# Two transformer layers with linear attention, softmax attention and mixture of experts

A Trainium2 kernel in raw Bass, and a series of changes to it. Each change is traced through the code, then its result is given.

The kernel is written as one program per engine (sp, pool, act, dve and pe), and semaphores order those programs. The first layer runs over four chunks of 512 tokens: pe transposes normalised rows into PS[0] and PS[1], act and dve split them into high and low fp16 parts, and pe projects keys, queries and values into PS[2] to PS[5]. act and dve form the features, dve scans running sums, pool forms numerator and denominator products, and dve divides them; PS[6] and PS[7] carry the gate and the output projection. The second layer projects queries, keys and values again, runs softmax attention by tiles, sorts tokens by expert and scatters their rows to blocks for the experts. Counts such as `proj`, `relus`, `v_read`, `xth`, `xtl`, `outT` and `gate_mid` order every reuse of a bank or buffer.

## The inputs

The reference program's inputs, by name, type and shape:

~~~text
L0_attn_x: float32 [1, 2048, 256]
L0_attn_W_qkv: float32 [768, 256]
L0_attn_W_out: float32 [256, 256]
L0_ffn_weight: float32 [256, 256]
L0_ffn_bias: float32 [256]
L1_attn_qkv_w: float32 [768, 256]
L1_attn_qkv_b: float32 [768]
L1_attn_out_w: float32 [256, 256]
L1_attn_out_b: float32 [256]
L1_attn_alibi_slopes: float32 [16]
L1_ffn_gate_w: float32 [8, 256]
L1_ffn_gate_b: float32 [8]
L1_ffn_w1: float32 [8, 512, 256]
L1_ffn_b1: float32 [8, 512]
L1_ffn_w2: float32 [8, 256, 256]
L1_ffn_b2: float32 [8, 256]
~~~

## The kernel

This version passes the check below. Parts that the changes do not touch are left out, as marked.

~~~python
from contextlib import ExitStack
import concourse.bass as bass
from concourse import mybir
F32, F16, BF16, I32 = mybir.dt.float32, mybir.dt.float16, mybir.dt.bfloat16, mybir.dt.int32
ALU = mybir.AluOpType
ACT = mybir.ActivationFunctionType
AX = mybir.AxisListType
P = 128
S, D = 2048, 256
H, HD = 16, 16
KK = D // P
NT = S // P
CH = 512
NC = S // CH
TC = CH // P
E, I = 8, 256
WS = 16.0
LN_EPS = 1e-5
L0_EPS = 1e-9
POS = 6
STORES = (((0, 2, 0), (0, 1, 2)), ((0, 1, 0), (0, 2, 1)))
PART_DMAS = 2
HALF_ROWS = P // 2
ROWS = POS + 3 * HD
ROWS_A = slice(0, ROWS)
ROWS_B = slice(HALF_ROWS, HALF_ROWS + ROWS + 3)
ROWS_MAX = slice(HALF_ROWS + ROWS, HALF_ROWS + ROWS + 3)
ROWS8 = POS * H // 2
SCORE, UNIT = 16.0, 1024.0
ORDER = (0, 1, 2, 3)
PAIRS = H // 2
BROWS = (3 * D + E) // 8
TILES = [2 * TC * (a + 1) for a in ORDER]
OFF = [sum(TILES[:s]) for s in range(NC)]
PER_PAIR = sum(TILES)
TOTAL = PAIRS * PER_PAIR
QUADS = 4
RING = 8
LEAD = 44
LAG = 3
WIDE = 44
SLOTS = 256
BLOCKS = (2 * S + E * (SLOTS - 1)) // SLOTS
FIRST_BLOCK, EVERY = 92, 20
def chunk_end(m):
    return PER_PAIR * (m // NC) + OFF[m % NC] + TILES[m % NC]
def ends_of(tile):
    c = [m for m in range(NC) if OFF[m] + TILES[m] == tile % PER_PAIR + 1]
    return NC * (tile // PER_PAIR) + c[0] if c else None
def place_a(tile):
    p, k = divmod(tile, PER_PAIR)
    c = max(c for c in range(NC) if OFF[c] <= k)
    j, k = divmod(k - OFF[c], TC * (ORDER[c] + 1))
    return p, c, j, k // (ORDER[c] + 1), k % (ORDER[c] + 1)
def place_b(tile):
    p, k = divmod(tile, PER_PAIR)
    c = max(c for c in range(NC) if OFF[c] <= k)
    g, k = divmod(k - OFF[c], QUADS)
    return p, c, k // 2, 2 * g + k % 2
TURN_AT = {chunk_end(m) - 1 + (17, 17, 11, 5)[m] if m < NC else chunk_end(m) - 1 + 5: m for m in range(NC * PAIRS)}
HEADS_AT = {chunk_end(m) - 1 + LEAD + 11: m for m in range(NC * PAIRS)}
BLOCK_AT = {FIRST_BLOCK + EVERY * b: b for b in range(BLOCKS)}
DOWN_AT = {n + 18: b for n, b in BLOCK_AT.items()}
FETCH_AT = {n - 20: b for n, b in BLOCK_AT.items()}
STORE_AT = {n + 1: b for n, b in DOWN_AT.items()}
STEPS = TOTAL + LEAD
END_PAIRS = [2 * c + r for c in ORDER for r in range(2)]
MARKED, GAP, PLACED, EXPERTS_KNOWN, SORTED = 3, 8, 21, 24, 28
END_AT = {650: 0, 655: 1, 661: 2, 665: 3, 675: 4, 679: 5}
ADD_AT = {TOTAL - 10 + 3 * n: t
          for n, t in enumerate([2 * q + r for q in END_PAIRS for r in range(2)])}
GATHERS = NT
GATHER_AT = {PER_PAIR * (PAIRS - 1) + 4 + 4 * n: n for n in range(NT)}
VALUES_AT = {PER_PAIR * p + LEAD + LAG + 3: p for p in range(1, PAIRS - 1)}
BANK7 = sorted([(n, 0, m) for n, m in TURN_AT.items()] + [(n, 1, m) for n, m in HEADS_AT.items()]
               + [(n, 2, b) for n, b in DOWN_AT.items()])
def ds(start, size):
    return bass.ds(start, size)
def build(nc, x, w_qkv0, w_out0, w_ffn, b_ffn, w_qkv1, b_qk1, b_v1, w_out1, b_out1, slopes, pos_rows, pick,
          masks, ident, table, gate_w, gate_b, w1, b1, w2, b2, out):
    ctx = ExitStack()
    with ctx:
        def sb(name, shape, dt=F32):
            return ctx.enter_context(nc.sbuf_tensor(name, shape, dt))
        def sem(name):
            return ctx.enter_context(nc.semaphore(name))
        XO = sb("XO", [P, NT, D])
        ACC = sb("ACC", [P, NT, D])
        XT = sb("XT", [P, 2, KK, S], F16)
        W1 = sb("W1", [P, 2, E * 1024], F16)
        W1H, W1L = W1[:, 0, :], W1[:, 1, :]
        WB = sb("WB", [P, 2, 2048])
        VV = sb("VV", [P, NT, D])
        OPS = sb("OPS", [P, 4, 2, S], F16)
        PR = sb("PR", [P, RING + 1, CH])
        YT = sb("YT", [P, 2, KK, CH])
        U = sb("U", [P, 2, CH])
        VS = sb("VS", [P, 4, NT, HD + 1])
        WO1 = sb("WO1", [P, KK, D])
        POSR = sb("POSR", [ROWS8, 2, S], F16)
        PICK = sb("PICK", [ROWS8, 2, 4])
        SLB = sb("SLB", [ROWS8, 2])
        SLR = sb("SLR", [ROWS8, 2])
        SLP = sb("SLP", [ROWS8, 3, 2], F16)
        SCL = sb("SCL", [ROWS8, 2, 2])
        MASK = sb("MASK", [P, 6, P], BF16)
        IDN = sb("IDN", [P, P])
        MV = sb("MV", [P, NT, 2])
        BST = sb("BST", [P, TC, 6])
        RSTD = sb("RSTD", [P, NT])
        VEPS = sb("VEPS", [P, NT])
        HALF = sb("HALF", [P, NT])
        ONES = sb("ONES", [P, 1])
        ZERO = sb("ZERO", [P, P], BF16)
        NIL = sb("NIL", [P, 1])
        TINY = sb("TINY", [P, 1])
        ONEB = sb("ONEB", [P, CH], BF16)
        NAUGHT = PR[:, RING, :].bitcast(F16)[:, 0:2 * D]
        BRW = sb("BRW", [BROWS, 8])
        BRR = sb("BRR", [BROWS, 2, 8])
        BRP = sb("BRP", [BROWS, 3, 8], BF16)
        BROW = sb("BROW", [3, 3 * D + E], BF16)
        BQK = sb("BQK", [P, 4])
        CAR = sb("CAR", [P, 4, 1])
        TG = sb("TG", [P, 2, 2, CH])
        PM = sb("PM", [P, 2, 2, TC, NC])
        NM = sb("NM", [P, 2, 2, TC])
        NR = sb("NR", [P, 2, 2, 2, TC])
        NP = sb("NP", [P, 2, 2, 3, TC], BF16)
        MT = sb("MT", [24, 2, P], F16)
        UNITS = sb("UNITS", [3, P], F16)
        RC = sb("RC", [P, 2, TC, 2])
        HS = sb("HS", [P, 2, TC, 2, HD + 1])
        GW = sb("GW", [P, KK, E])
        LG = sb("LG", [P, NT, E])
        TOP = sb("TOP", [P, 4, NT])
        WTS = sb("WTS", [P, 2, NT])
        HOT = sb("HOT", [P, E, NT], BF16)
        SLOT = sb("SLOT", [P, 2, NT], I32)
        EXPERT = sb("EXPERT", [P, 24], I32)
        B1 = sb("B1", [P, E, 2, 2])
        B1S = sb("B1S", [P, E, 3, 2])
        BB = sb("BB", [P, 2, 3, 2])
        ops32 = OPS[:, :, :, :].rearrange("p a b s -> p (a b s)").bitcast(F32)
        EX = ops32[:, 0:2048].rearrange("p (m n) -> p m n", m=4)
        RE = ops32[:, 2048:4096].rearrange("p (m n) -> p m n", m=4)
        PH = ops32[:, 4096:6144].rearrange("p (m n) -> p m n", m=4)
        KV = ops32[:, 6144:7168].rearrange("p (m n) -> p m n", m=2)
        KC = ops32[:, 7168:8192].rearrange("p (m n) -> p m n", m=2)
        pr32 = PR[:, :, :].rearrange("p r n -> p (r n)")
        STG = pr32[:, 2560:4608]
        NUM = pr32[:, 0:1024].rearrange("p (m n) -> p m n", m=2)
        DEN = pr32[:, 1024:2048].rearrange("p (m n) -> p m n", m=2)
        yt32 = YT[:, :, :, :].rearrange("p a b n -> p (a b n)")
        w2flat = WB[:, :, :].rearrange("p b n -> p (b n)")
        XTH, XTL = XT[:, 0], XT[:, 1]
        TH, GT = TG[:, 0], TG[:, 1]
        WQG = 3 * D + E
        WQH = w2flat[:, 0:WQG].bitcast(F16).rearrange("p (k n) -> p k n", k=KK)
        u32 = U[:, :, :].rearrange("p a n -> p (a n)")
        RT = u32[:, 0:512].rearrange("p (a t e) -> p a t e", a=4, t=NT)
        RUN = u32[:, 512:640]
        PLACE = u32[:, 640:768]
        FULL = u32[:, 768:960].rearrange("p (b e) -> p b e", b=24)
        NBLK, UPTO, BASE = u32[:, 960:968], u32[:, 968:976], u32[:, 976:984]
        FSLOT = u32[:, 984:1016].rearrange("p (a t) -> p a t", a=2)
        WQL = w2flat[:, WQG:2 * WQG].bitcast(F16).rearrange("p (k n) -> p k n", k=KK)
        TAB = pr32[:, S + D:S + D + E * NT + 8 + 24 + E * E]
        TQ = YT[:, 0]
        KVC = YT[:, 0]
        XN = ACC
        xt16 = XT[:, :, :, :].rearrange("p a k s -> p (a k s)")
        xt32 = xt16.bitcast(F32)
        YB = xt32[:, 0:1024].rearrange("p (b n) -> p b n", b=2)
        B2B = xt32[:, 3584:4096].rearrange("p (b d) -> p b d", b=2)
        GB = W1[:, :, :].rearrange("p a n -> p (a n)").bitcast(F32).rearrange("p (g a d) -> p g a d", g=GATHERS, a=2)
        W1B = [WB[:, b, 0:1024].bitcast(F16).rearrange("p (j n) -> p j n", j=2) for b in range(2)]
        W2B = [WB[:, b, 1024:1536].rearrange("p (f d) -> p f d", f=KK) for b in range(2)]
        XB = [WB[:, b, 1536:2048].bitcast(F16).rearrange("p (j k n) -> p j k n", j=2, k=KK) for b in range(2)]
# ... lines 180 to 183 left out
        FH = vv32[:, 1536:1792].bitcast(F16).rearrange("p (k n) -> p k n", k=KK)
        FL = vv32[:, 1792:2048].bitcast(F16).rearrange("p (k n) -> p k n", k=KK)
        WO0 = vv32[:, 2048:2560].rearrange("p (k n) -> p k n", k=KK)
        WF = vv32[:, 2560:3072].rearrange("p (k n) -> p k n", k=KK)
        QF = vv32[:, 3072:3584].rearrange("p (k n) -> p k n", k=KK)
        NF = vv32[:, 3584:4096].rearrange("p (k n) -> p k n", k=KK)
        RAW = [W1H[:, (E - 2) * 1024:].bitcast(F32), W1L[:, (E - 2) * 1024:].bitcast(F32)]
        STG3 = STG[:, 0:KK * 3 * D].rearrange("p (k n) -> p k n", k=KK)
        RAW_LAST = [STG[:, 0:1024], STG[:, 1024:2048]]
        QP = [part.bitcast(F16).rearrange("p (m j n) -> p m j n", m=2, j=2)[:, m] for part in
              (w2flat[:, 2 * WQG:2 * WQG + 1024], TG[:, :, :, :].rearrange("p a b n -> p (a b n)")[:, 0:1024])
              for m in range(2)]
        RIVAL = u32[:, 512:768].rearrange("p (t e f) -> p t e f", t=TC, e=E)
        EQUAL = u32[:, 768:1024].rearrange("p (t e f) -> p t e f", t=TC, e=E)
        PROWS = [w2flat[0:ROWS8, 2 * WQG + 1024 * n:2 * WQG + 1024 * n + 1024].bitcast(F16) for n in range(2)]
        parts = nc.dram_tensor("qk_parts", (2, 3, D, S), F16, kind="Internal").ap()
        bias_rows = nc.dram_tensor("bias_rows", (3, 3 * D + E), BF16, kind="Internal").ap()
        all_rows = nc.dram_tensor("position_rows", (2, ROWS8, 2, S), F16, kind="Internal").ap()
        x_rows = nc.dram_tensor("x_rows", (SLOTS * BLOCKS, 2 * D), F16, kind="Internal").ap()
        y_rows = nc.dram_tensor("y_rows", (SLOTS * BLOCKS, D), F32, kind="Internal").ap()
        x1_dram = nc.dram_tensor("x1_rows", (P, NT, D), F32, kind="Internal").ap()
        PS = [ctx.enter_context(nc.psum_tensor(f"bank{i}", [P, CH], F32)) for i in range(8)]
        MTP = PS[7][0:6 * TC, 256:256 + P // 2].bitcast(BF16)
# ... lines 207 to 267 left out
        def wait(eng, semaphore, count):
            if not (isinstance(count, int) and count <= 0):
                eng.wait_ge(semaphore, count)
        def raw_of(e):
            return (RAW_LAST if e >= E - 2 else RAW)[e % 2]
        def end_banks(n):
            return (PS[0], PS[1]) if n % 2 else (PS[5], PS[6])
# ... lines 275 to 281 left out
        def _(sp):
            def fetch_experts(q):
                for half in range(2):
                    e = 2 * q + half
                    sp.dma_start(raw_of(e), w1[:, 1024 * e:1024 * e + 1024]).then_inc(
                        (last_in if e >= E - 2 else raw_in)[half], 16)
# ... lines 288 to 313 left out
            def load_rows(h, half, done):
                base = HALF_ROWS * half
                sp.dma_start(OPS[base:base + POS, h % 4, :, :],
                             all_rows[h // 8, POS * (h % 8):POS * (h % 8) + POS, :, :]).then_inc(done, 16)
            def load_parts(h, half, cols, done):
                base = HALF_ROWS * half
                for side in range(2):
                    sp.dma_start(OPS[base + POS:base + ROWS, h % 4, side, cols],
                                 parts[side, :, HD * h:HD * h + HD, cols]).then_inc(done, 16)
            def load(h):
                for half in range(2):
                    load_rows(h, half, opa_in[h // 2 % 2])
                    load_parts(h, half, slice(0, S), opa_in[h // 2 % 2])
            sp.wait_ge(rows_kept[0], 32)
            sp.wait_ge(rows_kept[1], 32)
            sp.wait_ge(phi_q, 2 * NC)
            sp.wait_ge(scan_kv, 2 * NC)
            sp.wait_ge(numden, 2 * NC)
            for h in range(2):
                load_rows(h, 0, rows_in)
# ... lines 334 to 376 left out
            def store_block(b):
                sp.wait_ge(ye_copied, b + 1)
                sp.dma_start(y_rows[SLOTS * b:SLOTS * b + SLOTS, :].rearrange("(q p) d -> p q d", p=P),
                             YB[:, b % 2, :].rearrange("p (q d) -> p q d", d=D)).then_inc(y_stored[b % 2], 16)
# ... lines 381 to 400 left out
        def _(pool):
# ... lines 402 to 414 left out
            def rstd(k, tiles):
                pool.wait_ge(var_eps, k)
                pool.tensor_tensor(RSTD[:, tiles], VEPS[:, tiles], HALF[:, 0:TC], ALU.pow).then_inc(rstd_done, 1)
            pool.wait_ge(memset_done, 11)
            for c in range(NC):
                rstd(c + 1, slice(TC * c, TC * c + TC))
            def front(c):
                for m in range(2):
                    wait(pool, phi_q, 2 * c + m + 1)
                    wait(pool, scan_k, 2 * c + m + 1)
                    wait(pool, outT, 2 * c)
                    pool.tensor_tensor(DEN[:, m, :], PH[:, 2 + m, :], KC[:, m, :], ALU.mult).then_inc(nd2, 1)
                    wait(pool, scan_kv, 2 * c + m + 1)
                    pool.tensor_tensor(NUM[:, m, :], PH[:, 2 + m, :], KVC[:, m, :], ALU.mult).then_inc(numden, 1)
            def back(c):
                for r in range(2):
                    wait(pool, gate_mid, 2 * c + r + 1)
                    xs = XO[:, ds(TC * c + 2 * r, 2), :].rearrange("p t d -> p (t d)")
                    pool.tensor_tensor(xs, xs, GT[:, r, :], ALU.add).then_inc(x1_add, 1)
                if c:
                    rstd(NC + c, ds(TC * c - TC, TC))
            front(0)
            for c in range(NC - 1):
                front(c + 1)
                back(c)
            back(NC - 1)
            rstd(2 * NC, ds(TC * (NC - 1), TC))
            def head_values(h):
                pool.tensor_copy(VS[:, h % 4, :, 0:HD], VV[:, :, HD * h:HD * h + HD]).then_inc(vs_ready, 1)
            nought = NIL[:, 0:1].unsqueeze(1).broadcast_to([P, 2, TC])
            def maxima(m):
                par = m % 2
                pool.wait_ge(row_max, m + 1)
                pool.tensor_tensor(NP[:, par, :, 0, :], NM[:, par, :, :], nought, ALU.add).then_inc(max_part, 1)
                pool.wait_ge(max_part, 5 * m + 1)
                pool.tensor_tensor(NR[:, par, 0, :, :], NM[:, par, :, :], NP[:, par, :, 0, :], ALU.subtract).then_inc(max_part, 1)
                pool.wait_ge(max_part, 5 * m + 2)
                pool.tensor_tensor(NP[:, par, :, 1, :], NR[:, par, 0, :, :], nought, ALU.add).then_inc(max_part, 1)
                pool.wait_ge(max_part, 5 * m + 3)
                pool.tensor_tensor(NR[:, par, 1, :, :], NR[:, par, 0, :, :], NP[:, par, :, 1, :], ALU.subtract).then_inc(max_part, 1)
                pool.wait_ge(max_part, 5 * m + 4)
                pool.tensor_tensor(NP[:, par, :, 2, :], NR[:, par, 1, :, :], nought, ALU.add).then_inc(max_part, 1)
# ... lines 457 to 460 left out
            head_values(3)
            def scatter(tiles):
                for t in tiles:
                    pool.wait_ge(xr_low, t // 2 + 1)
                    for a in range(2):
                        pool.indirect_dma_start(
                            out=x_rows, out_offset=bass.IndirectOffsetOnAxis(ap=SLOT[:, a, t:t + 1], axis=0),
                            in_=XT[:, t % TC // 2, t % 2, CH * (t // TC):CH * (t // TC) + CH], in_offset=None).then_inc(x_scattered, 16)
# ... lines 469 to 477 left out
            pool.wait_ge(sorting, PLACED)
            pool.wait_ge(rows_zero, 16 * (SLOTS * BLOCKS // P // 2))
            scatter(range(0, 3))
            maxima(0)
            scatter(range(3, 6))
            maxima(1)
            scatter(range(6, 11))
            maxima(2)
            scatter(range(11, NT))
            for n in range(chunk_end(2), STEPS):
                ended = ends_of(n) if n < TOTAL else None
                if ended is not None:
                    maxima(ended)
                if n in VALUES_AT:
                    p = VALUES_AT[n]
                    pool.wait_ge(pv_done, PER_PAIR // QUADS * p)
# ... lines 494 to 497 left out
            pool.wait_ge(x1_in, 16)
            for n, pair in enumerate(END_PAIRS):
                pool.wait_ge(fin_b, n + 1)
                xs = ops32[:, CH * pair:CH * pair + CH]
                pool.tensor_tensor(xs, xs, GT[:, n % 2, :], ALU.add).then_inc(fin_x, 1)
        @block.scalar
        def _(act):
            act.dma_start(STG[:, 0:1536], w_qkv0.rearrange("p k n -> p (k n)")).then_inc(w_in0, 16)
            act.dma_start(IDN[:, :], ident).then_inc(const_in, 16)
            for n, bias in enumerate((b_ffn, b_out1, b_v1, gate_b)):
                rows = slice(D // 8 * n, min(D // 8 * n + D // 8, BROWS))
                act.dma_start(BRW[rows, :], bias.rearrange("o (p n) -> (o p) n", n=8)).then_inc(brow_in, 16)
            act.dma_start(WF[:, :, :], w_ffn).then_inc(w_ffn_in, 16)
# ... lines 511 to 517 left out
            act.wait_ge(w_in0, 16)
            act.activation(W0H[:, :, :].rearrange("p k n -> p (k n)"), STG[:, 0:1536], ACT.Copy, scale=WS).then_inc(w0h, 1)
            def high(c, k0):
                for k in range(KK):
                    wait(act, xt_ps, k0 + KK * c + k + 1)
                    act.activation(XTH[:, k, ds(CH * c, CH)], PS[k][:, :], ACT.Copy).then_inc(xth, 1)
            def front(c):
                if c == 0:
                    high(0, 0)
                if c == 2:
                    act.wait_ge(w_q1_in, 16)
                    act.activation(WQH[:, :, 0:3 * D], STG3, ACT.Copy, scale=WS).then_inc(wq1h, 1)
                    act.wait_ge(small_in, 16 * 6)
                    act.activation(WQH[:, :, 3 * D:], GW[:, :, :], ACT.Copy, scale=WS).then_inc(wq1h, 1)
                    high_parts(0)
                if c == 3:
                    position_rows(0)
                for n, (m, t) in enumerate(((0, 0), (1, 1), (2, 2), (3, 3))):
                    wait(act, proj, 6 * c + t + 1)
                    wait(act, phi_k if m < 2 else phi_q, 2 * c)
                    bank = PS[2 + t % 4]
                    act.activation(EX[:, m, :], bank[:, :], ACT.Exp, scale=1 / WS)
                    act.activation(RE[:, m, :], bank[:, :], ACT.Relu, scale=1 / WS).then_inc(relus, 1)
            def back(c):
                for r in range(2):
                    wait(act, z_ps, 2 * c + r + 1)
                    if c:
                        wait(act, x1_add, 2 * c - 1 + r)
                    act.activation(GT[:, r, :], PS[6 + r][:, :], ACT.Silu).then_inc(z_read, 1)
            def first_reciprocal(c):
                if c == 0:
                    act.wait_ge(memset_done, 11)
                for m in range(2):
                    act.wait_ge(nd2, 2 * c + m + 1)
                    if c:
                        act.wait_ge(rcp, 4 * c - 2 + 2 * m)
                    act.activation(U[:, m, :], DEN[:, m, :], ACT.Ln, bias=TINY[:, 0:1]).then_inc(rcp_log, 1)
                for m in range(2):
                    act.wait_ge(rcp_log, 2 * c + m + 1)
                    act.activation(U[:, m, :], U[:, m, :], ACT.Exp, scale=-1.0).then_inc(rcp_first, 1)
            def position_rows(eight):
                act.wait_ge(scl, 6)
                act.wait_ge(cast_in, 32)
                for side in range(2):
                    wait(act, rows_kept[side], 16 * eight)
                    act.activation(PROWS[side], POSR[:, side, :], ACT.Copy, scale=SCL[:, side, eight:eight + 1])\
                        .then_inc(rows_made, 1)
            def high_parts(q):
                for e in (2 * q, 2 * q + 1):
                    act.wait_ge(last_in[e % 2] if e >= E - 2 else raw_in[e % 2], 16 if e >= E - 2 else 16 * q + 16)
                    act.activation(W1H[:, 1024 * e:1024 * e + 1024], raw_of(e), ACT.Copy, scale=WS).then_inc(w1h_done, 1)
            front(0)
            for k in range(KK):
                act.wait_ge(ffn_t, k + 1)
                act.activation(FH[:, k, :], PS[6 + k][:, 0:D], ACT.Copy).then_inc(ffn_h, 1)
            high(1, 0)
            first_reciprocal(0)
            for c in range(NC - 1):
                front(c + 1)
                back(c)
                if c + 2 < NC:
                    high(c + 2, 0)
                first_reciprocal(c + 1)
            position_rows(1)
            back(NC - 1)
            high(0, KK * NC)
            act.wait_ge(phi_q, 2 * NC)
            act.wait_ge(scan_kv, 2 * NC)
            act.wait_ge(numden, 2 * NC)
            act.wait_ge(outT, 2 * NC)
            def values(c, tiles):
                for t in tiles:
                    tile = TC * c + t
                    bank = PS[6 + tile % 2]
                    act.wait_ge(v_ps, tile + 1)
                    act.activation(VV[:, tile, :], bank[:, 0:D], ACT.Copy, scale=1 / WS).then_inc(v_copied, 1)
                    act.activation(LG[:, tile, :], bank[:, D:D + E], ACT.Copy, scale=1 / WS).then_inc(lg_copied, 1)
            def part(m, j):
                scale = 1 / WS if m < 2 else SCORE * HD ** -0.5 / WS
                return act.activation(QP[m][:, j, :], PS[2 + m][:, :], ACT.Identity, scale=scale, bias=BQK[:, m:m + 1])
            def rows_high(c):
                act.wait_ge(v_ps, TC * c + TC)
                for r in range(2):
                    act.activation(XT[:, r, :, CH * c:CH * c + D], XN[:, TC * c + 2 * r:TC * c + 2 * r + 2, :],
                                   ACT.Copy).then_inc(xr_high, 1)
            act.wait_ge(gsplit, 1)
            for c in range(NC):
                if c == NC - 1:
                    values(c, range(TC))
                for m in range(4):
                    act.wait_ge(qk_ps, 4 * c + m + 1)
                    wait(act, parts_out[m], 16 * PART_DMAS * c)
                    if c == 0 and m == 0:
                        act.wait_ge(rows_kept[0], 32)
                        act.wait_ge(rows_kept[1], 32)
                    if c == 0 and m == 2:
                        act.wait_ge(x1_add, 2 * NC)
                    part(m, 0).then_inc(qk_p0, 1)
                if c + 1 < NC:
                    high(c + 1, KK * NC)
                if c:
                    rows_high(c - 1)
# ... lines 620 to 628 left out
            def gate_tanh(b, f):
                half = slice(SLOTS * f, SLOTS * f + SLOTS)
                act.wait_ge(up_ps, 4 * b + 2 * f + 2)
                if f == 0:
                    act.wait_ge(block_in[b % 2], 80 * (b // 2 + 1))
                    if b >= 2:
                        act.wait_ge(y_ready, 2 * b - 2)
                act.activation(TH[:, b % 2, half], PS[5][:, 0:SLOTS], ACT.Tanh, scale=0.851 / WS,
                               bias=BB[:, b % 2, 2, f:f + 1]).then_inc(gate_th, 1)
            def gate_linear(b, f):
                half = slice(SLOTS * f, SLOTS * f + SLOTS)
                act.activation(GT[:, b % 2, half], PS[5][:, 0:SLOTS], ACT.Identity,
                               bias=BB[:, b % 2, 0, f:f + 1]).then_inc(gate_read, 1)
            act.wait_ge(sorting, GAP)
            act.activation(TOP[:, 3, :], TOP[:, 2, :], ACT.Exp).then_inc(expd, 1)
            def max_rows(m):
                act.wait_ge(mt_ps, m + 1)
                if m >= 2:
                    act.wait_ge(mrow[(m - 2) % NC], 32 * ((m - 2) // NC + 1))
                act.activation(MT[:, m % 2, :], MTP, ACT.Copy, scale=1 / UNIT).then_inc(mt_copied, 1)
# ... lines 649 to 654 left out
            def chunk_out(m):
                act.wait_ge(pv_done, chunk_end(m) // QUADS)
                if m >= 2:
                    act.wait_ge(o_ps, m - 1)
# ... lines 659 to 699 left out
        def _(dve):
            def norm_stats(c, k0):
# ... lines 702 to 708 left out
                dve.tensor_scalar(VEPS[:, ds(TC * c, TC)], MV[:, ds(TC * c, TC), 1:2].rearrange("p a d -> p (a d)"),
                                  LN_EPS, None, ALU.add).then_inc(var_eps, 1)
            def norm_apply(c, k0):
                dve.wait_ge(rstd_done, k0 + c + 1)
                if k0:
                    dve.wait_ge(xt_ps, KK * (c + 1))
                for t in range(TC):
                    dve.tensor_scalar(XN[:, TC * c + t, :],
                                      XO[:, ds(TC * c + t, 1), :].rearrange("p a d -> p (a d)"),
                                      MV[:, ds(TC * c + t, 1), 0:1].rearrange("p a d -> p (a d)"),
                                      RSTD[:, ds(TC * c + t, 1)], ALU.subtract, ALU.mult).then_inc(xn, 1)
            def low(c, k0):
                for k in range(KK):
                    wait(dve, xth, k0 + KK * c + k + 1)
                    dve.tensor_tensor(XTL[:, k, ds(CH * c, CH)], PS[k][:, :], XTH[:, k, ds(CH * c, CH)],
                                      ALU.subtract).then_inc(xtl, 1)
            def split_biases():
                dve.wait_ge(brow_in, 16 * 4)
                dve.tensor_scalar(BRW[D // 4:, :], BRW[D // 4:, :], WS, None, ALU.mult).then_inc(bias_part, 1)
                dve.wait_ge(bias_part, 1)
                dve.tensor_copy(BRP[:, 0, :], BRW[:, :]).then_inc(bias_part, 1)
# ... lines 730 to 737 left out
            for c in range(NC):
                dve.wait_ge(x_in[c], 16)
                norm_stats(c, 0)
                if c == 0:
                    norm_apply(0, 0)
                    dve.wait_ge(w0h, 1)
                    dve.scalar_tensor_tensor(W0L[:, :, :].rearrange("p k n -> p (k n)"), STG[:, 0:1536], WS,
                                             W0H[:, :, :].rearrange("p k n -> p (k n)"),
                                             ALU.mult, ALU.subtract).then_inc(w0l, 1)
                    low(0, 0)
                    dve.wait_ge(w_ffn_in, 16)
                    dve.tensor_reduce(TOP[:, 0, 0:KK], WF[:, :, :], AX.X, ALU.add, apply_absolute_value=True)\
                        .then_inc(ffn_thr, 1)
                    dve.wait_ge(ffn_thr, 1)
# ... lines 752 to 767 left out
            dve.wait_ge(memset_done, 11)
            def ternary_low():
                for k in range(KK):
                    dve.wait_ge(ffn_h, k + 1)
                    dve.tensor_tensor(FL[:, k, :], PS[6 + k][:, 0:D], FH[:, k, :], ALU.subtract).then_inc(ffn_split, 1)
            def split_next_weights():
                dve.wait_ge(wq1h, 2)
                dve.scalar_tensor_tensor(WQL[:, :, 0:3 * D], STG3, WS, WQH[:, :, 0:3 * D], ALU.mult, ALU.subtract).then_inc(wq1l, 1)
                dve.wait_ge(small_in, 16 * 6)
                dve.scalar_tensor_tensor(WQL[:, :, 3 * D:], GW[:, :, :], WS, WQH[:, :, 3 * D:], ALU.mult, ALU.subtract).then_inc(wq1l, 1)
                dve.tensor_scalar(BQK[:, 2:4], BQK[:, 2:4], SCORE * HD ** -0.5, None, ALU.mult).then_inc(gsplit, 1)
            def front(c, more):
                if c >= 2:
                    gated(c - 2)
                if more:
                    norm_apply(c + 1, 0)
                if c == 1:
                    ternary_low()
                    prepare()
                if c == 2:
                    split_next_weights()
                for m in range(2):
                    wait(dve, relus, 4 * c + m + 1)
                    wait(dve, nd2, 2 * c)
                    dve.scalar_tensor_tensor(PH[:, m, :], EX[:, m, :], 1.0, RE[:, m, :], ALU.min, ALU.add)\
                        .then_inc(phi_k, 1)
                    wait(dve, phi_k, 2 * c + m + 1)
                    wait(dve, scan_k, 2 * c)
                    dve.tensor_tensor_scan(KC[:, m, :], ONES[:, 0:1].broadcast_to([P, CH]), PH[:, m, :],
                                           KC[:, m, CH - 1:CH] if c else CAR[:, m, :], ALU.mult, ALU.add)\
                        .then_inc(scan_k, 1)
                if more and c == 0:
                    low(c + 1, 0)
                for m in range(2):
                    dve.wait_ge(relus, 4 * c + m + 3)
                    wait(dve, numden, 2 * c)
                    dve.scalar_tensor_tensor(PH[:, 2 + m, :], EX[:, 2 + m, :], 1.0, RE[:, 2 + m, :], ALU.min, ALU.add)\
                        .then_inc(phi_q, 1)
                for m in range(2):
                    wait(dve, proj, 6 * c + 5 + m)
                    dve.scalar_tensor_tensor(KV[:, m, :], PS[2 + m][:, :], 1 / WS, PH[:, m, :], ALU.mult, ALU.mult)\
                        .then_inc(v_read, 1)
                    wait(dve, v_read, 2 * c + m + 1)
                    wait(dve, numden, 2 * c)
                    wait(dve, scan_kv, 2 * c)
                    dve.tensor_tensor_scan(KVC[:, m, :], ONES[:, 0:1].broadcast_to([P, CH]), KV[:, m, :],
                                           KVC[:, m, CH - 1:CH] if c else CAR[:, 2 + m, :], ALU.mult, ALU.add)\
                        .then_inc(scan_kv, 1)
                if more and c:
                    low(c + 1, 0)
            def back(c):
                for m in range(2):
                    dve.wait_ge(rcp_first, 2 * c + m + 1)
                    dve.scalar_tensor_tensor(DEN[:, m, :], DEN[:, m, :], L0_EPS, U[:, m, :], ALU.add, ALU.mult).then_inc(rcp, 1)
                    dve.wait_ge(rcp, 4 * c + 2 * m + 1)
                    dve.scalar_tensor_tensor(DEN[:, m, :], DEN[:, m, :], 2.0, U[:, m, :], ALU.subtract, ALU.mult).then_inc(rcp, 1)
                    dve.wait_ge(rcp, 4 * c + 2 * m + 2)
                    wait(dve, numden, 2 * c + m + 1)
                    wait(dve, s_ps, 2 * c)
                    dve.scalar_tensor_tensor(OT0[:, m, :], NUM[:, m, :], -1.0, DEN[:, m, :], ALU.mult, ALU.mult).then_inc(outT, 1)
            def gated(c):
                for r in range(2):
                    wait(dve, z_read, 2 * c + r + 1)
                    wait(dve, s_ps, 2 * c + r + 1)
                    dve.scalar_tensor_tensor(GT[:, r, :], PS[6 + r][:, :], HD ** -0.5, GT[:, r, :], ALU.mult, ALU.mult)\
                        .then_inc(gate_mid, 1)
            def next_stats(c):
                wait(dve, x1_add, 2 * c + 2)
                norm_stats(c, NC)
            def prepare():
                dve.wait_ge(small_in, 16 * 6)
                dve.tensor_scalar(SLP[:, 0, :], SLB[:, :], UNIT, None, ALU.mult).then_inc(slope_part, 1)
                dve.wait_ge(slope_part, 1)
                dve.scalar_tensor_tensor(SLR[:, :], SLB[:, :], UNIT, SLP[:, 0, :], ALU.mult, ALU.subtract).then_inc(slope_part, 1)
                dve.wait_ge(slope_part, 2)
                dve.tensor_copy(SLP[:, 1, :], SLR[:, :]).then_inc(slope_part, 1)
                dve.wait_ge(slope_part, 3)
                dve.tensor_tensor(SLR[:, :], SLR[:, :], SLP[:, 1, :], ALU.subtract).then_inc(slope_part, 1)
                dve.wait_ge(slope_part, 4)
                dve.tensor_copy(SLP[:, 2, :], SLR[:, :]).then_inc(slope_part, 1)
                dve.wait_ge(slope_part, 5)
                for side in range(2):
                    dve.tensor_scalar(SCL[:, side, :], SLP[:, 0, :], PICK[:, side, 0:1], PICK[:, side, 3:4],
                                      ALU.mult, ALU.add).then_inc(scl, 1)
                for j in (1, 2):
                    for side in range(2):
                        dve.wait_ge(scl, 2 * j)
                        dve.scalar_tensor_tensor(SCL[:, side, :], SLP[:, j, :], PICK[:, side, j:j + 1], SCL[:, side, :],
                                                 ALU.mult, ALU.add).then_inc(scl, 1)
            for c in range(NC):
                front(c, c + 1 < NC)
                if c >= 2:
                    next_stats(c - 2)
                back(c)
            norm_apply(0, NC)
            gated(NC - 2)
            next_stats(NC - 2)
            low(0, KK * NC)
            gated(NC - 1)
            next_stats(NC - 1)
            def scale_biases():
                dve.tensor_scalar(B1S[:, :, 0, :], B1[:, :, 0, :], WS, None, ALU.mult).then_inc(b1_prep, 1)
                dve.tensor_scalar(B1S[:, :, 2, :], B1[:, :, 0, :], 0.851, None, ALU.mult).then_inc(b1_prep, 1)
                dve.tensor_scalar(B1S[:, :, 1, :], B1[:, :, 1, :], 1.0, WS, ALU.add, ALU.mult).then_inc(b1_prep, 1)
            RANK, TMP, FIRST, SECOND = RT[:, 0], RT[:, 1], RT[:, 2], RT[:, 3]
            def rank(c, k):
# ... lines 874 to 876 left out
                lower = TAB[:, E * NT + 32:].rearrange("p (e f) -> p e f", e=E).unsqueeze(1).broadcast_to([P, TC, E, E])
                if c == 0 and k == 0:
                    dve.wait_ge(table_in, 16)
                if k == 0:
                    dve.wait_ge(lg_copied, TC * c + TC)
                wait(dve, ranked, 5 * c + k)
                if k == 0:
                    ins = dve.tensor_tensor(RIVAL, other, own, ALU.is_gt)
                elif k == 1:
                    ins = dve.tensor_tensor(EQUAL, other, own, ALU.is_equal)
                elif k == 2:
                    ins = dve.tensor_tensor(EQUAL, EQUAL, lower, ALU.mult)
                elif k == 3:
                    ins = dve.tensor_tensor(RIVAL, RIVAL, EQUAL, ALU.add)
                else:
# ... lines 892 to 898 left out
            def low_parts(q):
                for e in (2 * q, 2 * q + 1):
                    dve.wait_ge(w1h_done, e + 1)
                    dve.scalar_tensor_tensor(W1L[:, 1024 * e:1024 * e + 1024], raw_of(e), WS,
                                             W1H[:, 1024 * e:1024 * e + 1024], ALU.mult, ALU.subtract).then_inc(w1l_done, 1)
            norm_apply(1, NC)
            for c in range(NC):
                low_parts(c)
                if c + 1 < NC:
                    low(c + 1, KK * NC)
                if c + 2 < NC:
                    norm_apply(c + 2, NC)
                if c == 0:
                    scale_biases()
                elif c + 1 < NC:
                    rows_low(c - 1)
                if c:
# ... lines 916 to 1018 left out
            def row_maxima(m):
                a = ORDER[m % NC]
                dve.wait_ge(a_reduced, chunk_end(m))
                if m >= 2:
                    dve.wait_ge(mt_ps, m - 1)
# ... lines 1024 to 1026 left out
            def gather_groups(m):
                dve.wait_ge(o_ps, m + 1)
                dve.tensor_reduce(HS[:, m % 2], groups[:, :, :, 0:HD + 1, :], AX.X, ALU.add).then_inc(o_summed, 1)
            def inverse(m):
                dve.wait_ge(o_summed, m + 1)
                dve.reciprocal(RC[:, m % 2, :, :], HS[:, m % 2, :, :, HD:HD + 1].rearrange("p q j c -> p q (j c)")).then_inc(o_rc, 1)
# ... lines 1033 to 1091 left out
        def _(pe):
            mm = pe.matmul
            def transposes(c, k0):
                pe.wait_ge(xn, TC * (k0 + c) + TC)
                for k in range(KK):
# ... lines 1097 to 1100 left out
                    last.then_inc(xt_ps, 1)
            def pairs(out, weight, data, weight_first, last=True, first=True):
                for k in range(KK):
                    for j, (wp, dp) in enumerate(((0, 0), (1, 0), (0, 1))):
                        w, d = weight[wp](k), data[dp](k)
                        done = mm(out, w if weight_first else d, d if weight_first else w,
                                  start=first and k == 0 and j == 0, stop=last and k == KK - 1 and j == 2)
                return done
            def x_cols(c):
                return [lambda k: XTH[:, k, ds(CH * c, CH)], lambda k: XTL[:, k, ds(CH * c, CH)]]
            def x_tile(c, t):
                return [lambda k: XTH[:, k, ds(CH * c + P * t, P)], lambda k: XTL[:, k, ds(CH * c + P * t, P)]]
            def front(c):
                wait(pe, xth, KK * c + KK)
                wait(pe, xtl, KK * c + KK)
                for t, m in enumerate((2, 3, 0, 1, 4, 5)):
                    if t < 2:
                        wait(pe, v_read, 2 * c)
                    elif t < 4:
                        wait(pe, relus, 4 * c)
                    else:
                        wait(pe, relus, 4 * c + t - 3)
                    cols = slice(P * m, P * m + P)
                    pairs(PS[2 + t % 4][:, :], [lambda k: W0H[:, k, cols], lambda k: W0L[:, k, cols]],
                          x_cols(c), True).then_inc(proj, 1)
            def back(c):
                for r in range(2):
                    if c:
                        wait(pe, gate_mid, 2 * c - 1 + r)
                    for q in range(2):
                        mm(PS[6 + r][:, D * q:D * q + D], ONEB[0:3, 0:P], BROW[:, 0:D], start=True, stop=False)
                        last = pairs(PS[6 + r][:, D * q:D * q + D], [lambda k: FH[:, k, :], lambda k: FL[:, k, :]],
                                     x_tile(c, 2 * r + q), False, first=False)
                    last.then_inc(z_ps, 1)
                if c + 2 < NC:
                    transposes(c + 2, 0)
                if c == NC - 1:
                    transposes(0, NC)
                for r in range(2):
                    wait(pe, z_read, 2 * c + r + 1)
                    wait(pe, outT, 2 * c + 2)
                    for q in range(2):
                        for k in range(KK):
                            last = mm(PS[6 + r][:, D * q:D * q + D], OT0[:, k, P * (2 * r + q):P * (2 * r + q) + P],
                                      WO0[:, k, :], start=k == 0, stop=k == KK - 1)
                    last.then_inc(s_ps, 1)
            pe.wait_ge(const_in, 16)
            transposes(0, 0)
            pe.wait_ge(w0l, 1)
            front(0)
            transposes(1, 0)
            pe.wait_ge(ffn_q, 6)
# ... lines 1153 to 1156 left out
            for c in range(NC - 1):
                front(c + 1)
                if c == 0:
                    pe.wait_ge(small_in, 16 * 6)
# ... lines 1161 to 1166 left out
            def take_part(m, j):
                return mm(PS[2 + m][:, :], MASK[:, 4 + m // 2, :], QP[m][:, j, :], start=False, stop=True, skip_group_check=True)
            def project_values(c, tiles):
                cols = slice(2 * D, 3 * D + E)
                for t in tiles:
# ... lines 1172 to 1175 left out
                    if tile >= 2:
                        pe.wait_ge(lg_copied, tile - 1)
                    mm(bank, ONEB[0:3, 0:P], BROW[:, 2 * D:], start=True, stop=False)
                    pairs(bank, [lambda k: WQH[:, k, cols], lambda k: WQL[:, k, cols]], x_tile(c, t), False,
                          first=False).then_inc(v_ps, 1)
            def count_tokens():
# ... lines 1182 to 1185 left out
                mm(PS[6][:, 0:P], MASK[:, 3, :], marks, start=True, stop=True)
                mm(PS[6][:, P:2 * P], ONEB[:, 0:P], marks, start=True, stop=True).then_inc(count_ps, 1)
            pe.wait_ge(wq1l, 2)
            pe.wait_ge(cast_in, 32)
            pe.wait_ge(relus, 4 * NC)
            for c in range(NC):
                pe.wait_ge(xth, KK * (NC + c) + KK)
# ... lines 1193 to 1195 left out
                for m in range(4):
                    wait(pe, qk_p1, 4 * c - 3 + m)
                    cols = slice(P * m, P * m + P)
                    pairs(PS[2 + m][:, :], [lambda k: WQH[:, k, cols], lambda k: WQL[:, k, cols]],
                          x_cols(c), True).then_inc(qk_ps, 1)
                if c + 1 < NC:
                    transposes(c + 1, NC)
# ... lines 1203 to 1228 left out
            def a_place(tile):
                p, c, j, xq, gg = place_a(tile)
                bank = PS[tile % 4] if tile < WIDE else PS[(0, 1, 6)[tile % 3]]
                return bank, (2 * p + j) % 4, ORDER[c], xq, gg
# ... lines 1233 to 1251 left out
            def b_place(tile):
                p, c, j, k = place_b(tile)
                return PS[2 + tile % 2], (2 * p + j) % 4, ORDER[c], k, P * max(0, k - TC * ORDER[c])
# ... lines 1255 to 1305 left out
            def turn_maxima(m):
                pe.wait_ge(max_part, 5 * m + 5)
                pe.transpose(MTP, NP[:, m % 2, :, :, :].rearrange("p j i q -> p (j i q)"), MASK[:, 2, :]).then_inc(mt_ps, 1)
# ... lines 1309 to 1383 left out
def _rows(w):
    import numpy as np
    return np.ascontiguousarray(w.reshape(w.shape[0] // P, P, *w.shape[1:]).swapaxes(0, 1))
def _shape_constants():
# ... lines 1388 to 1407 left out
    pos_rows, pick = np.tile(pos_rows, (H // 2, 1, 1)), np.tile(pick, (H // 2, 1, 1))
    return table, pos_rows.astype(np.float32), pick, masks.astype(np.float32), np.eye(P, dtype=np.float32)
def kernel(L0_attn_x, L0_attn_W_qkv, L0_attn_W_out, L0_ffn_weight, L0_ffn_bias, L1_attn_qkv_w, L1_attn_qkv_b,
# ... lines 1411 to 1430 left out
    for name, v in arrays.items():
        v = np.ascontiguousarray(v)
        feed["in_" + name] = v
        ins[name] = nc.dram_tensor("in_" + name, v.shape, mybir.dt.from_np(v.dtype), kind="ExternalInput").ap()
    out = nc.dram_tensor("out_rows", (1, S, D), F32, kind="ExternalOutput").ap()
# ... lines 1436 to 1438 left out
~~~

## The check

Each version is built for the chip and then run in the instruction-level simulator with its race detector on. The run must end, and the outputs must be finite and agree with the reference within bounds. A version can fail by a data race (a PSUM bank conflict among them), a semaphore race, a deadlock, NaN or inf, wrong values, a read of memory that it has not written, or a refusal by the build. The simulator fills memory that was never written with NaN and refuses most reads of bytes that still belong to an earlier tile.

## Change 1, to the kernel above

~~~diff
--- before.py
+++ after.py
@@ -854,14 +854,16 @@
                         dve.wait_ge(scl, 2 * j)
                         dve.scalar_tensor_tensor(SCL[:, side, :], SLP[:, j, :], PICK[:, side, j:j + 1], SCL[:, side, :],
                                                  ALU.mult, ALU.add).then_inc(scl, 1)
+            front(0, True)
             for c in range(NC):
-                front(c, c + 1 < NC)
-                if c >= 2:
-                    next_stats(c - 2)
+                if c + 1 < NC:
+                    front(c + 1, c + 2 < NC)
+                if c == NC - 1:
+                    gated(c - 1)
+                    norm_apply(0, NC)
                 back(c)
-            norm_apply(0, NC)
-            gated(NC - 2)
-            next_stats(NC - 2)
+                if c:
+                    next_stats(c - 1)
             low(0, KK * NC)
             gated(NC - 1)
             next_stats(NC - 1)
~~~

The change makes dve issue front(c + 1) ahead of back(c), and moves gated(NC - 2), norm_apply(0, NC) and the next_stats calls accordingly. Two things are to be checked: whether norm_apply(0, NC) can get its rstd_done count before back(NC - 1) runs, and whether every relus and xth count that front(c + 1) awaits can be reached by act before dve issues back(c).

`norm_apply(0, NC)` waits for `rstd_done` 5. Pool's first four `rstd` calls give 4; the fifth stands in pool's `back(1)` and waits for `var_eps` 5, which `next_stats(0)` raises. Pool gets there through `front(2)` and `back(1)`, needing `outT` 4 and `gate_mid` 4. By then dve has issued `back(0)` to `back(2)`, `gated(0)` to `gated(2)` and `next_stats(0)`, so the count arrives without `back(3)`.

act's `front(c + 1)` sits behind `first_reciprocal(c)`, which needs `nd2` 2c + 2 and, for nonzero c, `rcp` 4c. dve's `back(c - 1)` brings `rcp` to 4c and `outT` to 2c, and the latter lets pool's `front(c)` raise `nd2`. The `relus` counts therefore come without `back(c)`.

`low(c + 2, 0)` needs `xth` up to 2c + 6, from `high(c + 2, 0)` behind act's `back(c)`. That needs `z_ps` 2c + 2 and `x1_add` 2c, which rest on `gated(c - 1)`, already issued in dve's `front(c + 1)`. pe's `back(c)` issues `transposes(c + 2, 0)` above its wait for `outT` 2c + 2. No wait in `front(c + 1)` needs `back(c)`.

Verdict: it passes the check.

Result: the version passed the check.

## Change 2, on top of change 1

~~~diff
--- before.py
+++ after.py
@@ -1115,11 +1115,11 @@
             def front(c):
                 wait(pe, xth, KK * c + KK)
                 wait(pe, xtl, KK * c + KK)
-                for t, m in enumerate((2, 3, 0, 1, 4, 5)):
+                for t, m in enumerate((2, 3, 4, 5, 0, 1)):
                     if t < 2:
+                        wait(pe, relus, 4 * c)
+                    elif t < 4:
                         wait(pe, v_read, 2 * c)
-                    elif t < 4:
-                        wait(pe, relus, 4 * c)
                     else:
                         wait(pe, relus, 4 * c + t - 3)
                     cols = slice(P * m, P * m + P)
~~~

The change makes pe's front project column blocks 4 and 5 before blocks 0 and 1, and swaps the relus and v_read waits of the first four steps. Two things are to be checked: whether the relus and v_read waits cover the last reader of each bank pe overwrites, and whether act's EX and RE reads and dve's KV read find their own projections in PS[2] to PS[5].

In chunk 0, dve's KV product reads PS[2] once `proj` reaches 5, and raises `v_read`. In chunk 1, pe's step 0 writes PS[2] behind three waits of `front`: `xth` 4, `xtl` 4 and `relus` 4. `relus` 4 covers act's reads only. `xtl` 4 comes from `low(1, 0)`, which dve's `front(0)` issues above the two `phi_q` instructions and the KV product. `v_read` 2 is first awaited at step 2, whose target is PS[4]. So pe's first matmul of chunk 1 and dve's read of PS[2] are unordered. The Trainium skill's page "PSUM — Partial Sum Buffer" says that two engines on one bank and quadrant collide, and that the hardware does not arbitrate.

act still takes the queries at steps 2 and 3 from PS[4] and PS[5], which now receive value blocks 4 and 5. dve's KV product finds query blocks 0 and 1 in PS[2] and PS[3]. That is a second fault, but wrong values show only when the outputs are compared; the unordered bank access in chunk 1 is met first, as a data race.

Verdict: it fails with a data race.

Result: the version failed with a data race.

~~~text
PsumBankConflict: PSUM bank conflict (core 0): PE WRITE(bank2) and the earlier DVE READ(bank2) both use PSUM bank 2, partitions 0-31, and nothing orders them: the earlier instruction is DVE instruction #71 and engine PE is only synchronized with DVE instructions through #68. Two engines may not access one 2048-byte PSUM bank within the same 32-partition quadrant at the same time, reads included and whether or not their bytes overlap (here partitions 0-127 on DVE and 0-127 on PE): the bank is one single-ported RAM per partition and the hardware does not arbitrate. On trn2 the NEFF runs to completion and NRT reports TRAINIUM_NC_ERROR_TYPE_PSUM_COLLISION (NRT_EXEC_COMPLETED_WITH_ERR, code 1004), a colliding read can return corrupted data and a colliding Activation or DVE write is mostly dropped; measured for every pairing of a PE write, an Activation read or write and a DVE read or write in one block, clean across quadrants and across banks. Order the two with a semaphore wait, or put them on different banks. (neuron-cc's scheduler fences such pairs, in a pass concourse does not run; Tile serializes the accesses to each PSUM bank.)
[cut]
~~~

## Change 3, to the kernel above

~~~diff
--- before.py
+++ after.py
@@ -532,7 +532,7 @@
                     high_parts(0)
                 if c == 3:
                     position_rows(0)
-                for n, (m, t) in enumerate(((0, 0), (1, 1), (2, 2), (3, 3))):
+                for n, (m, t) in enumerate(((0, 0), (1, 1), (2, 4), (3, 5))):
                     wait(act, proj, 6 * c + t + 1)
                     wait(act, phi_k if m < 2 else phi_q, 2 * c)
                     bank = PS[2 + t % 4]
~~~

The change makes act's front take EX and RE for m of 2 and 3 at projection steps 4 and 5, so from PS[2] and PS[3] instead of PS[4] and PS[5]. Two things are to be checked: whether pe's waits before rewriting PS[2] and PS[3] cover these act reads, and whether those banks hold the query projection when proj reaches the awaited counts.

act's reads of PS[2] and PS[3] for m of 2 and 3 end with `relus` 4c + 3 and 4c + 4. dve waits for both counts, `dve.wait_ge(relus, 4 * c + m + 3)`, above its two KV products, which raise `v_read` to 2c + 2. In chunk c + 1, pe's steps 0 and 1 await that count before rewriting the banks. So act's reads precede dve's reads, and both precede the overwrite. pe's steps 4 and 5 need only act's key reads, `relus` 4c + 1 and 4c + 2, so no circle forms.

Steps 4 and 5 project blocks 4 and 5, so at `proj` 6c + 5 and 6c + 6 the banks hold the values, not the queries. `PH[:, 2 + m, :]` becomes a positive feature of the values, the smaller of the exponential and 1 plus the relu.

Pool multiplies that same element into both `DEN` and `NUM`, and dve's `back` forms `NUM` over `DEN + L0_EPS`, element by element. The factor cancels except against `L0_EPS`, 1e-9. `KVC` and `KC` still come from the right projections, so the quotient stays close to that of the kernel above, which agrees with the reference.

Verdict: it passes the check.

Result: the version passed the check.
